# A change to a kernel

A Trainium2 kernel in raw Bass. Each change is traced through the code before it is run; then its result is given, and at the end why.

## The inputs

From the reference program:

~~~python
kernel_name = 'mk_cond_resid_d2_seqx_r8_15dd5c'
~~~

The reference program's inputs, by name, type and shape:

~~~text
x: float32 [128, 32, 512]
itok_B_0_2: int32 [128]
itok_B_78_3631: int32 [128]
L0_cond_W: float32 [512, 512]
L0_cond_lora_A: float32 [5, 512, 32]
L0_cond_lora_B_w: float32 [512, 32]
L1_cond_log_dt: float32 [32]
L1_cond_C: float32 [32, 64, 2]
L1_cond_log_A_real: float32 [32, 64]
L1_cond_A_imag: float32 [32, 64]
L1_cond_D: float32 [32]
~~~

## The kernel

This version passes the check below. Parts that the changes do not touch are left out, as marked.

~~~python
from contextlib import ExitStack
import math
import concourse.bass as bass
from concourse import mybir
F32 = mybir.dt.float32
F32R = mybir.dt.float32r
BF16 = mybir.dt.bfloat16
I32 = mybir.dt.int32
ALU = mybir.AluOpType
ACT = mybir.ActivationFunctionType
P = 128
H = 32
L = 512
CH = L // P
NLAB = 5
RANK = 32
LOW = (NLAB - 1) * RANK
LORA_SCALING = 0.5
NST = 64
LB = 32
LA = L // LB
HG = P // LA
NG = H // HG
PADK = P + L
GH = 4
GROUPS = H // GH
HALF = L // 2
RAW, TR, XR, LEAD = 4, 5, 4, 3
WARM = 7
ACT_KGEN, DVE_KGEN, PE_KGEN = 3, 3, 5
PAIRS = (4, 6)
FIRST = PAIRS[0]
ROUND = 1.5 * 2.0 ** 23
LN2_HI = 0.693145751953125
LN2_LO = 1.42860682030941723e-6
def conditioned_residual(nc, xt, idx, wt, a_lab, ab, log_dt, ssm, d_skip, out):
    ctx = ExitStack()
    with ctx:
        def sb(name, shape, dt=F32):
            return ctx.enter_context(nc.sbuf_tensor(name, shape, dt))
        def ps(name, shape):
            return ctx.enter_context(nc.psum_tensor(name, shape, F32))
        def sem(name):
            return ctx.enter_context(nc.semaphore(name))
        x_all = sb("x_all", [P, H, L])
# ... lines 46 to 60 left out
        with ExitStack() as starting:
            a_raw = starting.enter_context(nc.sbuf_tensor("a_raw", [P, CH, NLAB, RANK], F32))
            a_diff = starting.enter_context(nc.sbuf_tensor("a_diff", [P, CH, LOW], F32))
            ab_raw = starting.enter_context(nc.sbuf_tensor("ab_raw", [P, P + L], F32))
            warm = starting.enter_context(nc.sbuf_tensor("warm", [P, L], BF16))
            idx_i = starting.enter_context(nc.sbuf_tensor("idx_i", [P, 2, P], I32))
# ... lines 67 to 95 left out
        NQ, NP = H * LB, H * LA
        Q_AT, U_AT, V_AT, S_AT = 0, NQ, NQ + NP, NQ + 2 * NP
        zeros = sb("zeros", [H, P])
        with ExitStack() as early:
            phase = early.enter_context(nc.sbuf_tensor("phase", [P, NQ + 2 * NP + 2 * H], F32))
            fac_hi = early.enter_context(nc.sbuf_tensor("fac_hi", [P, NQ + NP], F32R))
            fac_lo = early.enter_context(nc.sbuf_tensor("fac_lo", [P, NQ + NP], F32R))
# ... lines 103 to 106 left out
        with ExitStack() as early:
            whole = early.enter_context(nc.sbuf_tensor("whole", [P, NQ + 2 * NP + 2 * H], F32))
            mag = early.enter_context(nc.sbuf_tensor("mag", [P, NQ + NP], F32))
# ... lines 110 to 112 left out
        k_pad = nc.dram_tensor("k_pad", (H, PADK), F32).ap()
# ... lines 114 to 119 left out
        x0_load = [sem(f"x0_load{c}") for c in range(CH)]
        x_load = [sem(f"x_load{g}") for g in range(1, GROUPS)]
        w_load = [sem(f"w_load{c}") for c in range(CH)]
        a_load = sem("a_load")
# ... lines 124 to 176 left out
        x_sum = sem("x_sum")
        op_hi_done = sem("op_hi_done")
        op_lo_done = sem("op_lo_done")
        x11_lo_done = sem("x11_lo_done")
        m_done = sem("m_done")
        alpha_read = sem("alpha_read")
        mixed = sem("mixed")
        xs_hi_done = sem("xs_hi_done")
        xs_lo_done = sem("xs_lo_done")
        t_hi_done = sem("t_hi_done")
        t_lo_done = sem("t_lo_done")
        y2_done = sem("y2_done")
        o_done = sem("o_done")
        block = ctx.enter_context(nc.Block())
        def f32(ap):
            return ap.bitcast(F32)
        def chunk_order(g):
            return (2, 3, 0, 1) if g == 0 else (0, 1, 2, 3)
        def y_bank(g, d):
            return k_pst[:, d, :] if g == 1 and d < 2 else y_ps[:, d, :]
        def cols(c):
            return slice(c * P, (c + 1) * P)
        def heads_of(g):
            return slice(GH * g, GH * g + GH)
        def buf_of(g):
            return slice(GH * (g % 2), GH * (g % 2) + GH)
        def split_count(g):
            return CH + 2 * g
        def w_parts(c):
            return ((1, slice(0, HALF)), (2, slice(HALF, L))) if c == 0 else ((c + 2, slice(0, L)),)
        LAST = H - 1
        fst, snd = slice(0, HALF), slice(HALF, L)
        w11, w12 = w_raw[:, 0:2, fst], w_raw[:, 2:4, fst]
        w21, w22 = w_raw[:, 0:2, snd], w_raw[:, 2:4, snd]
        s_raw = [w22, w11, w21, w12]
        s_high = [s_hi[:, 0, :, :], s_hi[:, 1, :, :], s_hi[:, 2, :, :], w_hi[:, 0:2, snd]]
        s_low = [s_lo[:, 0, :, :], s_lo[:, 1, :, :], s_lo[:, 2, :, :], w_lo[:, 0:2, snd]]
        def raw_of(i, name):
            heads = heads_of(PAIRS[i] + (name in ("T3", "X12", "X22", "T2")))
            return x_all[:, heads, fst if name in ("X11", "T1", "X12", "T3") else snd]
        def in_ring(t, at):
            return t[:, at:at + 2, :].rearrange("p s (h c) -> p (s h) c", c=HALF)
        buf_a, buf_b = buf_of(0), buf_of(1)
        place = {"R0": (in_ring(xs_hi, 0), in_ring(xs_lo, 0)), "R1": (in_ring(xs_hi, 2), in_ring(xs_lo, 2)),
                 "E": (xe_hi[:], xe_lo[:]),
                 "A0": (x_hi[:, buf_a, fst], x_lo[:, buf_a, fst]), "A1": (x_hi[:, buf_a, snd], x_lo[:, buf_a, snd]),
                 "B0": (x_hi[:, buf_b, fst], x_lo[:, buf_b, fst]), "B1": (x_hi[:, buf_b, snd], x_lo[:, buf_b, snd])}
        follows = {"X11": "X11", "X22": "T2", "X21": "T1", "T3": "T3", "T2": "X21", "T4": "X22", "T1": "T4"}
        places = [{"X11": "R0", "X21": "R1", "X22": "E", "T3": "A0", "T2": "A1", "T4": "B0", "T1": "B1"}]
        for _ in PAIRS[1:]:
            places.append({name: places[-1][follows[name]] for name in follows})
        def hi_of(i, name):
            return place[places[i][name]][0]
        def lo_of(i, name):
            return place[places[i][name]][1]
        op_order = ("X11", "X21", "X22", "T3", "T2", "T4", "T1")
        sum_order = ("T1", "T3", "T2", "T4")
        m_order = ("M1", "M6", "M5", "M7", "M2", "M3", "M4")
        mix_order = ("U2", "U3", "C22", "C12", "C21")
        used_by = {"X11": "M1", "X21": "M2", "X22": "M3", "T4": "M4", "T1": "M5", "T2": "M6", "T3": "M7"}
        def hi_at(i, name):
            return 7 * i + op_order.index(name) + 1
        def lo_at(i, name):
            return 6 * i + op_order.index(name)
        def sum_at(i, name):
            return 4 * i + sum_order.index(name) + 1
        def m_at(i, name, banks=2):
            return 14 * i + 2 * m_order.index(name) + banks
        def mix_at(i, name, banks=2):
            return 10 * i + 2 * mix_order.index(name) + banks
        def ring_user(at):
            i = len(PAIRS) - 1
            return m_at(i, next(used_by[name] for name in used_by if places[i][name] == at))
        alpha = [k_pst[:, 0, :], k_pst[:, 1, :]]
        beta = [y_ps[:, 0, :], y_ps[:, 1, :]]
        gamma = [y_ps[:, 2, :], y_ps[:, 3, :]]
        @block.sync
        def _(sp):
            def load_x(g):
                sp.dma_start(x_all[:, heads_of(g), :], xt[:, heads_of(g), :]).then_inc(x_load[g - 1], 16)
            sp.dma_start(ab_raw[:], ab).then_inc(ab_load, 16)
            for c in range(CH):
                sp.dma_start(x_all[:, 0:GH, cols(c)], xt[:, 0:GH, cols(c)]).then_inc(x0_load[c], 16)
            for half in range(2):
                rows = slice(NST * half, NST * half + NST)
                sp.dma_start(logs[rows, 1, :], ssm[:, 0, :]).then_inc(prm_load, 16)
                sp.dma_start(prm[rows, :, :], ssm[:, 1:4, :]).then_inc(prm_load, 16)
            sp.dma_start(logs[:, 0, :], log_dt.rearrange("(o h) -> o h", o=1).broadcast_to([P, H]))\
                .then_inc(prm_load, 16)
            sp.dma_start(d_all[:], d_skip.rearrange("(o h) -> o h", o=1).broadcast_to([P, H])).then_inc(prm_load, 16)
            load_x(1)
            sp.dma_start(idx_i[:], idx.rearrange("(o t) b -> o t b", o=1).broadcast_to([P, 2, P])).then_inc(idx_load, 16)
            for g in range(2, GROUPS):
                load_x(g)
            sp.wait_ge(consts, 3)
            sp.dma_start(k_pad[:, L:PADK], zeros[:]).then_inc(zeros_stored, 16)
            sp.wait_ge(k_out, 1)
            for j in range(HG):
                rows = k_pad[j:H:HG, 0:L].rearrange("g (a b) -> a g b", b=LB)
                sp.dma_start(rows, k_sb[LA * j:LA * j + LA, :, LB * j:LB * j + LB]).then_inc(k_stored, 16)
            sp.wait_ge(k_stored, 16 * HG)
            sp.wait_ge(zeros_stored, 16)
            def load_t(k):
                if k >= RAW:
                    sp.wait_ge(t_lo_done, k - RAW + 1)
                window = bass.AP(k_pad.tensor, k * PADK, [[1, P], [1, L]])
                sp.dma_start(t_raw[:, k % RAW, :], window).then_inc(t_load[k % RAW], 16)
            sp.wait_ge(s_lo_done, 4)
            AHEAD = RAW + TR - 2
# ... lines 286 to 298 left out
        def _(pool):
            own = [0]
            def step(ins):
                own[0] += 1
                ins.then_inc(pool_own, 1)
                pool.wait_ge(pool_own, own[0])
            g = nc.gpsimd
            for i, (tile, one) in enumerate(((ident, 1.0), (ident2, 2.0))):
                g.memset(tile[:], 0.0).then_inc(ident_zero, 1)
                pool.wait_ge(ident_zero, i + 1)
                g.affine_select(out=tile[:], in_=tile[:], compare_op=ALU.not_equal, fill=one, base=0,
                                pattern=[[-1, P]], channel_multiplier=1).then_inc(consts, 1)
# ... lines 311 to 324 left out
            step(g.memset(sign[NST:P, :], -1.0))
            pool.wait_ge(prm_load, 16 * 6)
            def ts(o, i, s1, s2, op0, op1):
                step(g.tensor_scalar(o, i, s1, s2, op0, op1))
            def tt(o, a, b, op):
                step(g.tensor_tensor(o, a, b, op))
            ts(d_all[:], d_all[:], 1.0, 1.0, ALU.add, ALU.mult)
            step(g.affine_select(out=d_at[:].rearrange("p (n j) -> p n j", j=HG),
                                 in_=d_all[:].rearrange("p (n j) -> p n j", j=HG), compare_op=ALU.is_equal, fill=0.0,
                                 base=-(LA - 1), pattern=[[0, NG], [-LA, HG]], channel_multiplier=1))
            ts(logs[:], logs[:], -87.0, 88.0, ALU.max, ALU.min)
            ts(e_k[:], logs[:], 1.0 / math.log(2.0), ROUND, ALU.mult, ALU.add)
            ts(e_k[:], e_k[:], 1.0, -ROUND, ALU.mult, ALU.add)
            ts(e_p[:], e_k[:], -LN2_HI, 0.0, ALU.mult, ALU.add)
            tt(e_r[:], logs[:], e_p[:], ALU.add)
            ts(e_p[:], e_k[:], -LN2_LO, 0.0, ALU.mult, ALU.add)
            tt(e_r[:], e_r[:], e_p[:], ALU.add)
            ts(e_p[:], e_r[:], 1.0 / math.factorial(7), 1.0 / math.factorial(6), ALU.mult, ALU.add)
            for n in range(5, -1, -1):
                tt(e_p[:], e_p[:], e_r[:], ALU.mult)
                ts(e_p[:], e_p[:], 1.0, 1.0 / math.factorial(n), ALU.mult, ALU.add)
            ts(e_i[:], e_k[:], 127.0, float(2 ** 23), ALU.add, ALU.mult)
            tt(ex[:], e_p[:], e_i[:].bitcast(F32), ALU.mult)
            dt, neg_re = ex[:, 0, :], ex[:, 1, :]
            a_im, c_re, c_im = prm[:, 0, :], prm[:, 1, :], prm[:, 2, :]
            tt(re_dta[:], dt, neg_re, ALU.mult)
            ts(re_dta[:], re_dta[:], -1.0, 0.0, ALU.mult, ALU.add)
            ts(half_a[:], re_dta[:], 0.5, 0.0, ALU.mult, ALU.add)
            tt(turns[:], a_im, dt, ALU.mult)
            ts(turns[:], turns[:], 1.0 / (2.0 * math.pi), 0.0, ALU.mult, ALU.add)
            g.nop().then_inc(k_base, 1)
            pool.wait_ge(w_hi_done, CH + 1)
            pool.wait_ge(w_lo_done, CH)
            g.tensor_tensor(w22, w21, w22, ALU.add).then_inc(s_sum, 1)
            pool.wait_ge(s_sum, 1)
            g.tensor_tensor(w21, w21, w11, ALU.subtract).then_inc(s_sum, 1)
            pool.wait_ge(s_sum, 2)
            g.tensor_tensor(w11, w22, w11, ALU.subtract).then_inc(s_sum, 1)
            pool.wait_ge(s_sum, 3)
            g.tensor_tensor(w12, w12, w11, ALU.subtract).then_inc(s_sum, 1)
            def split_s_lo(n):
                pool.wait_ge(s_hi_done, n + 1)
                g.tensor_tensor(s_low[n], s_raw[n], f32(s_high[n]), ALU.subtract).then_inc(s_lo_done, 1)
            def sums(i):
                x11, x12, x21, x22 = [raw_of(i, name) for name in ("X11", "X12", "X21", "X22")]
                pool.wait_ge(op_hi_done, hi_at(i, "X11"))
                g.tensor_tensor(lo_of(i, "X11"), x11, f32(hi_of(i, "X11")), ALU.subtract).then_inc(x11_lo_done, 1)
                pool.wait_ge(x_load[PAIRS[i]], 16)
                pool.wait_ge(x11_lo_done, i + 1)
                g.tensor_tensor(x11, x12, x11, ALU.subtract).then_inc(x_sum, 1)
                pool.wait_ge(x_sum, sum_at(i, "T1"))
                g.tensor_tensor(x12, x12, x22, ALU.subtract).then_inc(x_sum, 1)
                pool.wait_ge(x_sum, sum_at(i, "T3"))
                pool.wait_ge(op_lo_done, lo_at(i, "X22"))
                g.tensor_tensor(x22, x22, x11, ALU.subtract).then_inc(x_sum, 1)
                pool.wait_ge(x_sum, sum_at(i, "T2"))
                g.tensor_tensor(x21, x21, x22, ALU.subtract).then_inc(x_sum, 1)
            sums(0)
            pool.wait_ge(k_args, 1)
            for n in range(3):
                split_s_lo(n)
            pool.wait_ge(k_funcs, 3)
            tanh, sin_half, sin_one = half_a[:], phase[:, S_AT:S_AT + H], phase[:, S_AT + H:]
            T = [tmp[:, i, :] for i in range(12)]
            tt(T[0], neg_re, neg_re, ALU.mult)
            tt(T[1], a_im, a_im, ALU.mult)
            tt(T[0], T[0], T[1], ALU.add)
            ts(T[1], tanh, -1.0, 1.0, ALU.mult, ALU.add)
            own[0] += 1
            g.tensor_tensor(T[2], T[0], T[1], ALU.mult).then_inc(pool_own, 1)
            pool.wait_ge(pool_own, own[0])
            g.nop().then_inc(k_den, 1)
            ts(T[3], tanh, 1.0, 0.0, ALU.add, ALU.add)
            tt(T[4], sin_half, sin_half, ALU.mult)
            tt(T[4], T[4], T[3], ALU.mult)
            tt(T[4], tanh, T[4], ALU.subtract)
            ts(T[4], T[4], 2.0, 0.0, ALU.mult, ALU.add)
            tt(T[5], T[3], sin_one, ALU.mult)
            tt(T[6], T[5], a_im, ALU.mult)
            tt(T[7], T[4], neg_re, ALU.mult)
            tt(T[6], T[6], T[7], ALU.subtract)
            tt(T[7], T[5], neg_re, ALU.mult)
            tt(T[8], T[4], a_im, ALU.mult)
            tt(T[7], T[7], T[8], ALU.add)
            tt(T[8], c_re, T[6], ALU.mult)
            tt(T[9], c_im, T[7], ALU.mult)
            tt(T[9], T[8], T[9], ALU.add)
            tt(T[8], c_re, T[7], ALU.mult)
            tt(T[10], c_im, T[6], ALU.mult)
            tt(T[10], T[8], T[10], ALU.subtract)
            pool.wait_ge(k_recip, 1)
            ts(recip[:], recip[:], 2.0, 0.0, ALU.mult, ALU.add)
            tt(T[9], T[9], recip[:], ALU.mult)
            ts(T[9], T[9], sign[:], 1.0, ALU.mult, ALU.mult)
            tt(T[10], T[10], recip[:], ALU.mult)
            g.nop().then_inc(k_gains, 1)
            split_s_lo(3)
            for i in range(1, len(PAIRS)):
                sums(i)
            pool.wait_ge(k_copied, 1)
            at_zero = k_sb[:].rearrange("p n (j b) -> p n j b", b=LB)[:, :, :, LB - 1]
            g.tensor_tensor(at_zero, at_zero, d_at[:].rearrange("p (n j) -> p n j", j=HG), ALU.add).then_inc(k_out, 1)
            for k in range(H):
                pool.wait_ge(t_hi_done, k + 1)
                if k >= TR:
                    pool.wait_ge(y2_done, k - TR + 1)
                g.tensor_tensor(t_lo[:, k % TR, :], t_raw[:, k % RAW, ::-1], f32(t_hi[:, k % TR, :]),
                                ALU.subtract).then_inc(t_lo_done, 1)
        @block.scalar
        def _(act):
            s = nc.scalar
            def load_w(c):
                act.dma_start(w_raw[:, c, :], wt[cols(c), :]).then_inc(w_load[c], 16)
            def split_chunk_hi(c):
                act.wait_ge(x0_load[c], 16)
                s.copy(x_hi[:, 0:GH, cols(c)], x_all[:, 0:GH, cols(c)]).then_inc(x_hi_done, 1)
                for n, o in w_parts(c):
                    act.wait_ge(w_sum, n)
                    s.copy(w_hi[:, c, o], w_raw[:, c, o]).then_inc(w_hi_done, 1)
# ... lines 444 to 452 left out
            def split_x_hi(g, pair):
                act.wait_ge(x_load[g - 1], 16)
                if g >= 2:
                    act.wait_ge(x_used, g - 1)
                b, h = GH * (g % 2) + 2 * pair, GH * g + 2 * pair
                s.copy(x_hi[:, b:b + 2, :], x_all[:, h:h + 2, :]).then_inc(x_hi_done, 1)
            def stack_low(g):
                act.wait_ge(low_read, (NLAB - 1) * (g + 1))
                if g - 2 >= FIRST:
                    act.wait_ge(m_done, m_at((g - 2 - FIRST) // 2, "M4" if g in PAIRS else "M3"))
                elif g >= 2:
                    act.wait_ge(y_done, CH * (g - 1))
                sel = low_sel[:].rearrange("r h b -> r (h b)")
                s.copy(low_stack[0:RANK, g % 2, :], sel).then_inc(lowst_hi, 1)
                s.copy(low_stack[2 * RANK:3 * RANK, g % 2, :], sel).then_inc(lowst_hi2, 1)
            def evict(g, i):
                act.wait_ge(y_done, CH * g + i + 1)
                d = chunk_order(g)[i]
                s.copy(x_all[:, heads_of(g), cols(d)], y_bank(g, d).rearrange("p (h b) -> p h b", b=P))\
                    .then_inc(y_read, 1)
            def split_xs_hi(h):
                if h < GH * FIRST:
                    act.wait_ge(y_read, CH * (h // GH + 1))
                else:
                    i = (h // GH - FIRST) // 2
                    act.wait_ge(alpha_read, 4 * i + 4)
                    act.wait_ge(mixed, mix_at(i, "C21"))
                if h < XR:
                    act.wait_ge(m_done, ring_user("R0" if h < 2 else "R1"))
                else:
                    act.wait_ge(y2_done, h - XR + 1)
                s.copy(xs_hi[:, h % XR, :], x_all[:, h, :]).then_inc(xs_hi_done, 1)
            def split_t_hi(k):
                act.wait_ge(t_load[k % RAW], 16 * (k // RAW + 1))
                if k >= TR:
                    act.wait_ge(y2_done, k - TR + 1)
                s.copy(t_hi[:, k % TR, :], t_raw[:, k % RAW, ::-1]).then_inc(t_hi_done, 1)
            def ahead(h):
                if h + LEAD < H:
                    split_t_hi(h + LEAD)
                    split_xs_hi(h + LEAD)
            def split_op_hi(i, name):
                if name in sum_order:
                    act.wait_ge(x_sum, sum_at(i, name))
                if i > 0:
                    act.wait_ge(m_done, m_at(i - 1, used_by[follows[name]]))
                elif name in sum_order:
                    act.wait_ge(x_used, FIRST - (name in ("T3", "T2")))
                s.copy(hi_of(i, name), raw_of(i, name)).then_inc(op_hi_done, 1)
            def k_functions():
                act.wait_ge(k_args, 1)
                s.activation(half_a[:], half_a[:], ACT.Tanh).then_inc(k_funcs, 1)
                s.activation(mag[:], mag[:], ACT.Exp).then_inc(k_funcs, 1)
                s.activation(phase[:], phase[:], ACT.Sin, scale=2.0 * math.pi).then_inc(k_funcs, 1)
            def k_factors_hi():
                act.wait_ge(k_factors, 1)
                s.copy(fac_hi[:], phase[:, 0:NQ + NP]).then_inc(k_fac_hi, 1)
            def copy_k():
                act.wait_ge(k_product, 1)
                s.copy(k_sb[:], k_ps).then_inc(k_copied, 1)
            for g in range(FIRST):
                if g == 0:
                    split_x_hi(1, 0)
                    split_x_hi(1, 1)
                elif 1 < g < FIRST - 1:
                    split_x_hi(g + 1, 0)
                    split_x_hi(g + 1, 1)
                if g == 2:
                    for n in range(3):
                        act.wait_ge(s_sum, 4)
                        s.copy(s_high[n], s_raw[n]).then_inc(s_hi_done, 1)
                    act.wait_ge(x_load[FIRST - 1], 16)
                    split_op_hi(0, "X11")
                    split_op_hi(0, "X21")
                    act.wait_ge(a_summed, 1)
                    s.copy(a_sum_hi[:], a_sum).then_inc(a_sum_hi_done, 1)
                    act.wait_ge(b_diffed, 1)
                    s.mul(b_diff[:], ab_raw[0:3 * RANK, P:P + HALF], LORA_SCALING).then_inc(b_diff_hi_done, 1)
                if g == FIRST - 1:
                    split_op_hi(0, "T3")
                    split_op_hi(0, "T2")
                if g != 1:
                    stack_low(g)
                if g == 2:
                    act.wait_ge(x_load[FIRST], 16)
                    act.wait_ge(a_sum_lo_done, 1)
                    act.wait_ge(b_diff_lo_done, 1)
                    split_op_hi(0, "X22")
                if g == 0:
                    split_x_hi(2, 0)
                    split_x_hi(2, 1)
                    stack_low(1)
                evict(g, 0)
                evict(g, 1)
                if g == ACT_KGEN:
                    k_functions()
                if g == PE_KGEN:
                    k_factors_hi()
                evict(g, 2)
                if g == PE_KGEN:
                    copy_k()
                evict(g, 3)
            for i, g in enumerate(PAIRS):
                heads_a = heads_of(g)
                split_op_hi(i, "T4")
                split_op_hi(i, "T1")
                if i == 0:
                    s.copy(s_high[3], s_raw[3]).then_inc(s_hi_done, 1)
                if g == PE_KGEN + 1 and i > 0:
                    copy_k()
                stack_low(g)
                act.wait_ge(op_lo_done, lo_at(i, "T4"))
                for d in range(2):
                    act.wait_ge(m_done, m_at(i, "M1", d + 1))
                    s.copy(x_all[:, heads_a, cols(2 + d)], alpha[d].rearrange("p (h b) -> p h b", b=P))\
                        .then_inc(alpha_read, 1)
                stack_low(g + 1)
                if i + 1 < len(PAIRS):
                    act.wait_ge(x_load[g + 2], 16)
                    split_op_hi(i + 1, "X11")
                if g == PE_KGEN - 1:
                    k_factors_hi()
                if i + 1 == len(PAIRS):
                    for h in range(LEAD):
                        split_t_hi(h)
                        if h < 2:
                            split_xs_hi(h)
                act.wait_ge(op_lo_done, lo_at(i, "T1"))
                for d in range(2):
                    act.wait_ge(m_done, m_at(i, "M2", d + 1))
                    s.copy(x_all[:, heads_a, cols(d)], alpha[d].rearrange("p (h b) -> p h b", b=P))\
                        .then_inc(alpha_read, 1)
                if i + 1 < len(PAIRS):
                    act.wait_ge(x_load[g + 1], 16)
                    for name in ("X21", "X22", "T3", "T2"):
                        split_op_hi(i + 1, name)
            for h in range(2, LEAD):
                split_xs_hi(h)
            for h in range(H):
                ahead(h)
        @block.tensor
        def _(pe):
            mm = nc.tensor.matmul
            pe.wait_ge(warm_zero, 1)
            for _ in range(WARM):
                mm(low_ps[:, 0, :], warm[:, 0:P], warm[:], start=True, stop=True)
            pe.wait_ge(consts, 2)
            for c in range(CH):
                mm(fold_ps[c][:, cols(c)], ident[:], ident2[:], start=True, stop=False, skip_group_check=True)
            pe.wait_ge(ab_load, 16)
            for c in range(CH):
                r = slice(RANK * c, RANK * c + RANK)
                mm(fold_ps[c], ab_raw[r, 0:P], ab_raw[r, P:P + L], start=False, stop=True,
                   skip_group_check=True).then_inc(folded, 1)
            def moving(t, g, c):
                return t[:, buf_of(g), cols(c)]
            def by_head(o):
                return o.rearrange("p (h b) -> p h b", b=P)
            def low(g, c):
                o = by_head(low_ps[:, g % 2, :])
                mm(o, a_hi[:, c, :], moving(x_hi, g, c), start=(c == 0), stop=False)
                mm(o, a_lo[:, c, :], moving(x_hi, g, c), start=False, stop=False)
                return mm(o, a_hi[:, c, :], moving(x_lo, g, c), start=False, stop=(c == CH - 1))
            def base(g, d, c):
                o = by_head(y_bank(g, d))
                mm(o, w_hi[:, c, cols(d)], moving(x_hi, g, c), start=(c == 0), stop=False, skip_group_check=True)
                mm(o, w_lo[:, c, cols(d)], moving(x_hi, g, c), start=False, stop=False, skip_group_check=True)
                return mm(o, w_hi[:, c, cols(d)], moving(x_lo, g, c), start=False, stop=False, skip_group_check=True)
            def times_b(g, d):
                pe.wait_ge(lowst_hi2, g + 1)
                pe.wait_ge(lowst_lo, g + 1)
                mm(y_bank(g, d), b_stack[:, cols(d)], low_stack[:, g % 2, :], start=False, stop=True,
                   skip_group_check=True).then_inc(y_done, 1)
            def chunk(c):
                pe.wait_ge(x_hi_done, c + 1)
                for d in range(CH):
                    if c > 0 or d % 2 == 0:
                        pe.wait_ge(w_hi_done, c + 2 if c > 0 else d // 2 + 1)
                    mm(by_head(y_ps[:, d, :]), w_hi[:, c, cols(d)], moving(x_hi, 0, c), start=(c == 0), stop=False,
                       skip_group_check=True)
                pe.wait_ge(x_lo_done, c + 1)
                for d in range(CH):
                    mm(by_head(y_ps[:, d, :]), w_hi[:, c, cols(d)], moving(x_lo, 0, c), start=False, stop=False,
                       skip_group_check=True)
                pe.wait_ge(w_lo_done, c + 1)
                for d in range(CH):
                    last = mm(by_head(y_ps[:, d, :]), w_lo[:, c, cols(d)], moving(x_hi, 0, c), start=False, stop=False,
                              skip_group_check=True)
                return last
            def low_group(g):
                pe.wait_ge(x_hi_done, split_count(g))
                pe.wait_ge(x_lo_done, split_count(g))
                if g >= 2:
                    pe.wait_ge(low_read, (NLAB - 1) * (g - 1))
                for c in range(CH):
                    last = low(g, c)
                last.then_inc(low_done, 1)
            def base_of(g, d):
                if g == 2 and d < 2:
                    pe.wait_ge(y_read, chunk_order(0).index(d) + 1)
                elif g == 1 and d >= 2:
                    pe.wait_ge(y_read, chunk_order(0).index(d) + 1)
                elif g > 1:
                    pe.wait_ge(y_read, CH * (g - 1) + d + 1)
                for c in range(CH):
                    last = base(g, d, c)
                return last
            def k_matmuls():
                pe.wait_ge(k_fac_hi, 1)
                pe.wait_ge(k_fac_lo, 1)
                pe.wait_ge(y_read, CH + 2)
                for n in range(NG):
                    o = k_ps[:, n, :]
                    rows = slice(NQ + n * HG * LA, NQ + (n + 1) * HG * LA)
                    at = slice(n * HG * LB, (n + 1) * HG * LB)
                    mm(o, fac_hi[:, rows], fac_hi[:, at], start=True, stop=False, skip_group_check=True)
                    mm(o, fac_lo[:, rows], fac_hi[:, at], start=False, stop=False, skip_group_check=True)
                    last = mm(o, fac_hi[:, rows], fac_lo[:, at], start=False, stop=True, skip_group_check=True)
                last.then_inc(k_product, 1)
            def blocks(o, h, lag, first, n, ends):
                b, u = h % XR, h % TR
                x = slice((first - lag) * P, (first - lag + n) * P)
                mm(o, t_hi[:, u, cols(lag)], xs_hi[:, b, x], start=(lag == 0), stop=False, skip_group_check=True)
                mm(o, t_lo[:, u, cols(lag)], xs_hi[:, b, x], start=False, stop=False, skip_group_check=True)
                return mm(o, t_hi[:, u, cols(lag)], xs_lo[:, b, x], start=False, stop=ends, skip_group_check=True)
            def wait_head(h):
                pe.wait_ge(xs_hi_done, h + 1)
                pe.wait_ge(xs_lo_done, h + 1)
                pe.wait_ge(t_hi_done, h + 1)
                pe.wait_ge(t_lo_done, h + 1)
                if h >= 2:
                    pe.wait_ge(o_done, h - 1)
            def pass2(h):
                wait_head(h)
                o, b, u = y2_ps[h % 2], h % XR, h % TR
                near, far = cols(0), cols(CH - 1)
                for t, x in ((t_hi, xs_hi), (t_lo, xs_hi), (t_hi, xs_lo)):
                    mm(o, t[:, u, near], x[:, b, :], start=(t is t_hi and x is xs_hi), stop=False, skip_group_check=True)
                    mm(o[:, far], t[:, u, far], x[:, b, near], start=False, stop=False, skip_group_check=True)
                for lag in (1, 2):
                    last = blocks(o[:, lag * P:L], h, lag, lag, CH - lag, lag == 2)
                last.then_inc(y2_done, 1)
# ... lines 695 to 729 left out
            def three(o, wh, wl, x, xl, start, stop):
                mm(o, wh, x, start=start, stop=False, skip_group_check=True)
                mm(o, wl, x, start=False, stop=False, skip_group_check=True)
                return mm(o, wh, xl, start=False, stop=stop, skip_group_check=True)
            def low_of(g, first, stop, wh, wl, i, name):
                o = by_head(low_ps[:, g % 2, :])
                for c in range(2):
                    last = three(o, wh[:, c, :], wl[:, c, :], hi_of(i, name)[:, :, cols(c)],
                                 lo_of(i, name)[:, :, cols(c)], first and c == 0, stop and c == 1)
                return last
            def product(o, d, wh, wl, i, name, start):
                for c in range(2):
                    last = three(by_head(o[d]), wh[:, c, cols(d)], wl[:, c, cols(d)], hi_of(i, name)[:, :, cols(c)],
                                 lo_of(i, name)[:, :, cols(c)], start and c == 0, False)
                return last
            def plus_b(o, d, b, g):
                return mm(o[d], b, low_stack[:, g % 2, :], start=False, stop=True, skip_group_check=True)
            def wait_op(i, name):
                pe.wait_ge(op_hi_done, hi_at(i, name))
                if name != "X11":
                    pe.wait_ge(op_lo_done, lo_at(i, name))
            def wait_low(g):
                pe.wait_ge(lowst_hi2, g + 1)
                pe.wait_ge(lowst_lo, g + 1)
# ... lines 754 to 756 left out
            def pair(i):
                g = PAIRS[i]
                pe.wait_ge(x11_lo_done, i + 1)
                wait_op(i, "X21")
                pe.wait_ge(low_read, (NLAB - 1) * (g - 1))
                low_of(g, True, False, a_hi[:, 0:2, :], a_lo[:, 0:2, :], i, "X11")
                low_of(g, False, True, a_hi[:, 2:4, :], a_lo[:, 2:4, :], i, "X21").then_inc(low_done, 1)
                wait_op(i, "X22")
                if i == 0:
                    pe.wait_ge(a_sum_hi_done, 1)
                    pe.wait_ge(a_sum_lo_done, 1)
                pe.wait_ge(low_read, (NLAB - 1) * g)
                low_of(g + 1, True, False, a_sum_hi[:], a_sum_lo[:], i, "X22")
                wait_op(i, "T3")
                low_of(g + 1, False, True, a_hi[:, 0:2, :], a_lo[:, 0:2, :], i, "T3").then_inc(low_done, 1)
                if g == PE_KGEN + 1:
                    pe.wait_ge(k_copied, 1)
# ... lines 774 to 777 left out
                for d in range(2):
                    product(alpha, d, w11_hi, w11_lo, i, "X11", True).then_inc(m_done, 1)
                wait_op(i, "T2")
                pe.wait_ge(s_hi_done, 3)
                pe.wait_ge(s_lo_done, 3)
                for d in range(2):
                    if i > 0:
                        pe.wait_ge(mixed, mix_at(i - 1, "C21", d + 1))
                    else:
                        pe.wait_ge(y_read, CH * (FIRST - 1) + d + 1)
                    product(beta, d, s_high[1], s_low[1], i, "T2", True).then_inc(m_done, 1)
                wait_op(i, "T1")
                for d in range(2):
                    if i > 0:
                        pe.wait_ge(mixed, mix_at(i - 1, "C12", d + 1))
                    else:
                        pe.wait_ge(y_read, CH * (FIRST - 1) + d + 3)
                    product(gamma, d, s_high[0], s_low[0], i, "T1", True)
                    if d == 0:
                        wait_low(g + 1)
                    plus_b(gamma, d, b_stack[:, cols(2 + d)], g + 1).then_inc(m_done, 1)
                for d in range(2):
                    pe.wait_ge(mixed, mix_at(i, "U2", d + 1))
                    product(beta, d, s_high[2], s_low[2], i, "T3", False).then_inc(m_done, 1)
                for d in range(2):
                    pe.wait_ge(alpha_read, 4 * i + d + 1)
                    product(alpha, d, w12_hi, w12_lo, i, "X21", False)
                    plus_b(alpha, d, b_stack[:, cols(d)], g).then_inc(m_done, 1)
                if i == 0:
# ... lines 807 to 810 left out
                for d in range(2):
                    pe.wait_ge(mixed, mix_at(i, "C22", d + 1))
                    product(gamma, d, s_high[3], s_low[3], i, "X22", False)
                    plus_b(gamma, d, b_diff[:, cols(d)], g + 1).then_inc(m_done, 1)
                for d in range(2):
                    pe.wait_ge(mixed, mix_at(i, "U3", d + 1))
                    product(beta, d, w22_hi, w22_lo, i, "T4", False)
                    plus_b(beta, d, b_stack[:, cols(2 + d)], g).then_inc(m_done, 1)
            for i in range(len(PAIRS)):
                pair(i)
                if PAIRS[i] == PE_KGEN - 1:
                    pe.wait_ge(alpha_read, 4 * i + 4)
                    k_matmuls()
            for h in range(LAST):
                if h < 2:
                    pe.wait_ge(alpha_read, 4 * len(PAIRS) - 1 + h)
                pass2(h)
            wait_head(LAST)
# ... lines 829 to 837 left out
        def _(dve):
            v = nc.vector
            own = [0]
            def step(ins):
                own[0] += 1
                ins.then_inc(dve_own, 1)
                dve.wait_ge(dve_own, own[0])
            def split_chunk(c):
                dve.wait_ge(folded, c + 1)
                dve.wait_ge(w_load[c], 16)
                for _, o in w_parts(c):
                    v.scalar_tensor_tensor(w_raw[:, c, o], fold_ps[c][:, o], LORA_SCALING, w_raw[:, c, o],
                                           ALU.mult, ALU.add).then_inc(w_sum, 1)
                dve.wait_ge(x_hi_done, c + 1)
                v.tensor_tensor(x_lo[:, 0:GH, cols(c)], x_all[:, 0:GH, cols(c)],
                                f32(x_hi[:, 0:GH, cols(c)]), ALU.subtract).then_inc(x_lo_done, 1)
                dve.wait_ge(w_hi_done, c + 2)
                v.tensor_tensor(w_lo[:, c, :], w_raw[:, c, :], f32(w_hi[:, c, :]), ALU.subtract)\
                    .then_inc(w_lo_done, 1)
# ... lines 857 to 883 left out
            def split_x_lo(g, pair):
                dve.wait_ge(x_hi_done, split_count(g - 1) + pair + 1)
                b, h = GH * (g % 2) + 2 * pair, GH * g + 2 * pair
                v.tensor_tensor(x_lo[:, b:b + 2, :], x_all[:, h:h + 2, :], f32(x_hi[:, b:b + 2, :]),
                                ALU.subtract).then_inc(x_lo_done, 1)
            def select_low(g):
# ... lines 890 to 902 left out
                v.tensor_tensor(low_stack[mid, g % 2, :], low_sel[:].rearrange("r h b -> r (h b)"),
                                f32(low_stack[0:RANK, g % 2, :]), ALU.subtract).then_inc(lowst_lo, 1)
            def split_xs_lo(h):
                dve.wait_ge(xs_hi_done, h + 1)
                v.tensor_tensor(xs_lo[:, h % XR, :], x_all[:, h, :], f32(xs_hi[:, h % XR, :]),
                                ALU.subtract).then_inc(xs_lo_done, 1)
            def ts(o, i, s1, s2, op0, op1):
                step(v.tensor_scalar(o, i, s1, s2, op0, op1))
            def tt(o, a, b, op):
                step(v.tensor_tensor(o, a, b, op))
            def outer(o, col, ramp, n):
                tt(o.rearrange("p (h n) -> p h n", n=n), col.unsqueeze(2).to_broadcast([P, H, n]),
                   ramp.unsqueeze(1).to_broadcast([P, H, n]), ALU.mult)
            def k_phases():
                dve.wait_ge(k_base, 1)
                outer(phase[:, Q_AT:U_AT], turns[:], ramp_b[:], LB)
                outer(phase[:, U_AT:V_AT], turns[:], ramp_a[:], LA)
                ts(phase[:, V_AT:S_AT], phase[:, U_AT:V_AT], shift[:, 1:2], 1.0, ALU.add, ALU.mult)
                ts(phase[:, Q_AT:V_AT], phase[:, Q_AT:V_AT], shift[:, 0:1], 1.0, ALU.add, ALU.mult)
                ts(phase[:, S_AT:S_AT + H], turns[:], 0.5, 0.0, ALU.mult, ALU.add)
                ts(phase[:, S_AT + H:], turns[:], 1.0, 0.0, ALU.mult, ALU.add)
            def k_wraps():
                ts(whole[:], phase[:], 1.0, ROUND, ALU.mult, ALU.add)
                ts(whole[:], whole[:], 1.0, -ROUND, ALU.mult, ALU.add)
                tt(phase[:], phase[:], whole[:], ALU.subtract)
                outer(mag[:, 0:NQ], re_dta[:], ramp_b[:], LB)
                own[0] += 1
                v.tensor_tensor(mag[:, NQ:NQ + NP].rearrange("p (h n) -> p h n", n=LA),
                                re_dta[:].unsqueeze(2).to_broadcast([P, H, LA]),
                                ramp_a[:].unsqueeze(1).to_broadcast([P, H, LA]), ALU.mult).then_inc(dve_own, 1)
                dve.wait_ge(dve_own, own[0])
                v.nop().then_inc(k_args, 1)
            def k_reciprocal():
                dve.wait_ge(k_den, 1)
                v.reciprocal(recip[:], tmp[:, 2, :]).then_inc(k_recip, 1)
            def k_scale():
                dve.wait_ge(k_gains, 1)
                q, cu, cv = phase[:, Q_AT:U_AT], phase[:, U_AT:V_AT], phase[:, V_AT:S_AT]
                def by_head(o, col):
                    o = o.rearrange("p (h n) -> p h n", n=LA)
                    tt(o, o, col.unsqueeze(2).to_broadcast([P, H, LA]), ALU.mult)
                tt(q, q, mag[:, 0:NQ], ALU.mult)
                tt(cu, cu, mag[:, NQ:NQ + NP], ALU.mult)
                tt(cv, cv, mag[:, NQ:NQ + NP], ALU.mult)
                by_head(cu, tmp[:, 9, :])
                by_head(cv, tmp[:, 10, :])
                v.tensor_tensor(cu, cu, cv, ALU.add).then_inc(k_factors, 1)
            mask = len_mask[:].rearrange("p d b -> p (d b)")
            def merge(h):
                if h + LEAD < H:
                    split_xs_lo(h + LEAD)
                dve.wait_ge(y2_done, h + 1)
                v.copy_predicated(x_all[:, h, :], mask, y2_ps[h % 2]).then_inc(o_done, 1)
            def split_op_lo(i, name):
                dve.wait_ge(op_hi_done, hi_at(i, name))
                v.tensor_tensor(lo_of(i, name), raw_of(i, name), f32(hi_of(i, name)), ALU.subtract)\
                    .then_inc(op_lo_done, 1)
            def k_factors_lo():
                dve.wait_ge(k_fac_hi, 1)
                v.tensor_tensor(fac_lo[:], phase[:, 0:NQ + NP], f32(fac_hi[:]), ALU.subtract).then_inc(k_fac_lo, 1)
            def length_mask():
                for d in range(CH):
                    step(v.tensor_scalar(len_mask[:, d, :], len_f, l_iota[:, d:d + 1], None, ALU.is_gt))
            for g in range(FIRST):
                if g == 0:
                    split_x_lo(1, 0)
                    split_x_lo(1, 1)
                select_low(g)
                if g == 1:
                    split_x_lo(2, 1)
                elif 1 < g < FIRST - 1:
                    split_x_lo(g + 1, 0)
                    split_x_lo(g + 1, 1)
                if g == 1:
                    k_phases()
                if g == 2:
                    split_op_lo(0, "X21")
                    dve.wait_ge(a_sum_hi_done, 1)
                    v.tensor_tensor(a_sum_lo[:], a_sum, f32(a_sum_hi[:]), ALU.subtract).then_inc(a_sum_lo_done, 1)
                    dve.wait_ge(b_diff_hi_done, 1)
                    v.scalar_tensor_tensor(b_diff[lo, :], ab_raw[lo, P:P + HALF], LORA_SCALING, f32(b_diff[lo, :]),
                                           ALU.mult, ALU.subtract).then_inc(b_diff_lo_done, 1)
                    k_wraps()
                    split_op_lo(0, "X22")
                if g == DVE_KGEN:
                    k_reciprocal()
                if g == DVE_KGEN + 1:
                    k_scale()
                if g == PE_KGEN:
                    k_factors_lo()
                    length_mask()
                if g == FIRST - 1:
                    split_op_lo(0, "T3")
                    split_op_lo(0, "T2")
            for i, g in enumerate(PAIRS):
                a, b = heads_of(g), heads_of(g + 1)
                def mix(d, o, p, bank, m):
                    dve.wait_ge(m_done, m_at(i, m, d + 1))
                    v.tensor_tensor(o, p, bank[d].rearrange("p (h b) -> p h b", b=P), ALU.add).then_inc(mixed, 1)
                split_op_lo(i, "T4")
                split_op_lo(i, "T1")
                select_low(g)
                select_low(g + 1)
                for d in range(2):
                    dve.wait_ge(alpha_read, 4 * i + d + 1)
                    mix(d, x_all[:, b, cols(d)], x_all[:, a, cols(2 + d)], beta, "M6")
                if g == PE_KGEN - 1:
                    k_scale()
                for d in range(2):
                    mix(d, x_all[:, b, cols(2 + d)], x_all[:, a, cols(2 + d)], beta, "M7")
                for d in range(2):
                    dve.wait_ge(mixed, mix_at(i, "U3", d + 1))
                    u3 = x_all[:, b, cols(2 + d)]
                    mix(d, u3, u3, gamma, "M5")
                if g == PE_KGEN - 1:
                    k_factors_lo()
                    length_mask()
                if i + 1 < len(PAIRS):
                    split_op_lo(i + 1, "X21")
                    split_op_lo(i + 1, "X22")
                else:
                    for h in range(2):
                        split_xs_lo(h)
                for d in range(2):
                    u2 = x_all[:, b, cols(d)]
                    mix(d, u2, u2, gamma, "M3")
                if i + 1 < len(PAIRS):
                    split_op_lo(i + 1, "T3")
                for d in range(2):
                    m1 = x_all[:, a, cols(2 + d)]
                    mix(d, m1, m1, beta, "M4")
                if i + 1 < len(PAIRS):
                    split_op_lo(i + 1, "T2")
            for h in range(2, LEAD):
                split_xs_lo(h)
            for h in range(LAST):
                merge(h)
            for n, c in enumerate((slice(HALF, L), slice(0, HALF))):
                dve.wait_ge(y2_done, H + n)
                v.copy_predicated(x_all[:, LAST, c], mask[:, c], y2_ps[1 - n][:, c]).then_inc(o_done, 1)
def kernel(x, itok_B_0_2, itok_B_78_3631, L0_cond_W, L0_cond_lora_A, L0_cond_lora_B_w,
           L1_cond_log_dt, L1_cond_C, L1_cond_log_A_real, L1_cond_A_imag, L1_cond_D):
    import numpy as np
    import concourse.bacc as bacc
    from concourse.bass_utils import run_bass_kernel_spmd
    C = np.asarray(L1_cond_C)
    ssm = np.stack([np.asarray(L1_cond_log_A_real).T, np.asarray(L1_cond_A_imag).T,
                    C[:, :, 0].T, C[:, :, 1].T], axis=1)
    A = np.asarray(L0_cond_lora_A)
    arrays = {
        "xt": np.asarray(x).reshape(P, H, CH, P).transpose(3, 1, 2, 0).reshape(P, H, L),
        "idx": np.stack([np.asarray(itok_B_0_2), np.asarray(itok_B_78_3631)], axis=0),
        "wt": np.asarray(L0_cond_W).T,
        "a_lab": A.reshape(NLAB, CH, P, RANK).transpose(2, 1, 0, 3),
        "ab": np.concatenate([A[0].reshape(CH, P, RANK).transpose(0, 2, 1).reshape(CH * RANK, P),
                              np.tile(np.asarray(L0_cond_lora_B_w).T, (CH, 1))], axis=1),
        "log_dt": np.asarray(L1_cond_log_dt),
        "ssm": ssm,
        "d_skip": np.asarray(L1_cond_D),
    }
    arrays = {"in_" + k: np.ascontiguousarray(v) for k, v in arrays.items()}
    nc = bacc.Bacc("TRN2", target_bir_lowering=False, num_devices=1)
    args = [nc.dram_tensor(k, v.shape, mybir.dt.from_np(v.dtype), kind="ExternalInput").ap()
            for k, v in arrays.items()]
    out = nc.dram_tensor("out_0", (P, H, L), F32, kind="ExternalOutput").ap()
    conditioned_residual(nc, *args, out)
    r = run_bass_kernel_spmd(nc, [arrays], core_ids=[0])
    return np.ascontiguousarray(r.results[0]["out_0"].reshape(P, H, CH, P).transpose(3, 1, 2, 0).reshape(P, H, L))
~~~

## The check

Each version is built for the chip and then run in the instruction-level simulator with its race detector on. The run must end, and the outputs must be finite and agree with the reference within bounds. A version can fail by a data race, a semaphore race, a deadlock, NaN or inf, wrong values, a read of memory that it has not written, or a refusal by the build. The simulator fills memory that was never written with NaN and refuses most reads of bytes that still belong to an earlier tile.

## Change 1, to the kernel above

~~~diff
--- before.py
+++ after.py
@@ -229,7 +229,7 @@
             return place[places[i][name]][0]
         def lo_of(i, name):
             return place[places[i][name]][1]
-        op_order = ("X11", "X21", "X22", "T3", "T2", "T4", "T1")
+        op_order = ("X11", "X22", "X21", "T3", "T2", "T4", "T1")
         sum_order = ("T1", "T3", "T2", "T4")
         m_order = ("M1", "M6", "M5", "M7", "M2", "M3", "M4")
         mix_order = ("U2", "U3", "C22", "C12", "C21")
@@ -378,6 +378,7 @@
                 pool.wait_ge(op_lo_done, lo_at(i, "X22"))
                 g.tensor_tensor(x22, x22, x11, ALU.subtract).then_inc(x_sum, 1)
                 pool.wait_ge(x_sum, sum_at(i, "T2"))
+                pool.wait_ge(op_lo_done, lo_at(i, "X21"))
                 g.tensor_tensor(x21, x21, x22, ALU.subtract).then_inc(x_sum, 1)
             sums(0)
             pool.wait_ge(k_args, 1)
@@ -523,7 +524,6 @@
                         s.copy(s_high[n], s_raw[n]).then_inc(s_hi_done, 1)
                     act.wait_ge(x_load[FIRST - 1], 16)
                     split_op_hi(0, "X11")
-                    split_op_hi(0, "X21")
                     act.wait_ge(a_summed, 1)
                     s.copy(a_sum_hi[:], a_sum).then_inc(a_sum_hi_done, 1)
                     act.wait_ge(b_diffed, 1)
@@ -538,6 +538,7 @@
                     act.wait_ge(a_sum_lo_done, 1)
                     act.wait_ge(b_diff_lo_done, 1)
                     split_op_hi(0, "X22")
+                    split_op_hi(0, "X21")
                 if g == 0:
                     split_x_hi(2, 0)
                     split_x_hi(2, 1)
@@ -568,10 +569,14 @@
                         .then_inc(alpha_read, 1)
                 stack_low(g + 1)
                 if i + 1 < len(PAIRS):
+                    act.wait_ge(x_load[g + 1], 16)
                     act.wait_ge(x_load[g + 2], 16)
-                    split_op_hi(i + 1, "X11")
+                    for name in ("X11", "X22", "X21"):
+                        split_op_hi(i + 1, name)
                 if g == PE_KGEN - 1:
                     k_factors_hi()
+                if i + 1 < len(PAIRS):
+                    split_op_hi(i + 1, "T3")
                 if i + 1 == len(PAIRS):
                     for h in range(LEAD):
                         split_t_hi(h)
@@ -583,9 +588,7 @@
                     s.copy(x_all[:, heads_a, cols(d)], alpha[d].rearrange("p (h b) -> p h b", b=P))\
                         .then_inc(alpha_read, 1)
                 if i + 1 < len(PAIRS):
-                    act.wait_ge(x_load[g + 1], 16)
-                    for name in ("X21", "X22", "T3", "T2"):
-                        split_op_hi(i + 1, name)
+                    split_op_hi(i + 1, "T2")
             for h in range(2, LEAD):
                 split_xs_hi(h)
             for h in range(H):
@@ -976,21 +979,20 @@
                 if g == 1:
                     k_phases()
                 if g == 2:
-                    split_op_lo(0, "X21")
                     dve.wait_ge(a_sum_hi_done, 1)
                     v.tensor_tensor(a_sum_lo[:], a_sum, f32(a_sum_hi[:]), ALU.subtract).then_inc(a_sum_lo_done, 1)
                     dve.wait_ge(b_diff_hi_done, 1)
                     v.scalar_tensor_tensor(b_diff[lo, :], ab_raw[lo, P:P + HALF], LORA_SCALING, f32(b_diff[lo, :]),
                                            ALU.mult, ALU.subtract).then_inc(b_diff_lo_done, 1)
+                    split_op_lo(0, "X22")
+                    split_op_lo(0, "X21")
                     k_wraps()
-                    split_op_lo(0, "X22")
                 if g == DVE_KGEN:
                     k_reciprocal()
                 if g == DVE_KGEN + 1:
                     k_scale()
                 if g == PE_KGEN:
                     k_factors_lo()
-                    length_mask()
                 if g == FIRST - 1:
                     split_op_lo(0, "T3")
                     split_op_lo(0, "T2")
@@ -1014,20 +1016,18 @@
                     dve.wait_ge(mixed, mix_at(i, "U3", d + 1))
                     u3 = x_all[:, b, cols(2 + d)]
                     mix(d, u3, u3, gamma, "M5")
+                if i + 1 < len(PAIRS):
+                    for name in ("X22", "X21", "T3"):
+                        split_op_lo(i + 1, name)
+                else:
+                    length_mask()
+                    for h in range(2):
+                        split_xs_lo(h)
                 if g == PE_KGEN - 1:
                     k_factors_lo()
-                    length_mask()
-                if i + 1 < len(PAIRS):
-                    split_op_lo(i + 1, "X21")
-                    split_op_lo(i + 1, "X22")
-                else:
-                    for h in range(2):
-                        split_xs_lo(h)
                 for d in range(2):
                     u2 = x_all[:, b, cols(d)]
                     mix(d, u2, u2, gamma, "M3")
-                if i + 1 < len(PAIRS):
-                    split_op_lo(i + 1, "T3")
                 for d in range(2):
                     m1 = x_all[:, a, cols(2 + d)]
                     mix(d, m1, m1, beta, "M4")
~~~

### Trace

1. The hunks in the diff's order:
- `op_order` swaps X21 and X22, so every `hi_at` and `lo_at` for those names moves.
- Pool `sums` gains a wait on `op_lo_done` for X21 before it writes x21.
- ACT, g == 2: the X21 hi split moves from after X11 to after X22.
- ACT pair loop: X11, X22, X21 of pair 1 come after `stack_low(g + 1)`, T3 after `k_factors_hi`, T2 after the M2 alpha copies. The `x_load[g + 1]` wait moves up.
- DVE, g == 2: X22 lo then X21 lo, both before `k_wraps`. The `length_mask` call under g == PE_KGEN goes.
- DVE pair loop: X22, X21, T3 lo after the M5 mixes. `length_mask` moves to the last pair, before the first `split_xs_lo` calls. `k_factors_lo` follows these.

2. Counts. `hi_at`: X11 7i+1, X22 7i+2, X21 7i+3, T3 7i+4, T2 7i+5, T4 7i+6, T1 7i+7. `lo_at`: X22 6i+1, X21 6i+2, T3 6i+3, T2 6i+4, T4 6i+5, T1 6i+6.
- ACT pair 0 issues X11, X22, X21 (g=2), T3, T2 (g=3), T4, T1: 1 to 7. Pair 1: X11, X22, X21, T3, T2, then T4, T1: 8 to 14.
- DVE pair 0: X22, X21, T3, T2, T4, T1: 1 to 6. Pair 1: X22, X21, T3, T2, T4, T1: 7 to 12.

Both streams match `op_order`, and each semaphore has one incrementing engine in the printed lines. No wait is satisfied by the wrong operand.

3. Can Pool overwrite raw data still being split? `g.tensor_tensor(x22, x22, x11, ...)` follows `lo_at(i, "X22")` = 1 or 7; DVE's X22 lo itself followed X22 hi. X21 lo now comes after X22 lo, so the old wait would not cover x21. The added `pool.wait_ge(op_lo_done, lo_at(i, "X21"))` requires 2 or 8 before `g.tensor_tensor(x21, x21, x22, ...)`, and X21 lo waited for X21 hi. x11 is protected by `x11_lo_done`; x12 is read only as T3 after x_sum 2 or 6. The added line closes this.

4. Loads. X21(0) reads group 4, under `x_load[FIRST - 1]`. X22(0) reads group 5, under `x_load[FIRST]`. For pair 1, `x_load[5]` and `x_load[6]` (groups 6 and 7) are both awaited before X11, X22 and X21. Pool reads group 7 after its own `x_load[PAIRS[i]]` wait.

5. Destination reuse for pair 1, with m_done totals M1=2, M6=4, M5=6, M7=8, M2=10, M3=12, M4=14:
- X11 to R0 waits M1 (2).
- X22 to A1, formerly T2, waits M6 (4).
- X21 to B1, formerly T1, waits M5 (6).
- T3 to A0 waits M7 (8).
- T2 to R1, formerly X21, waits M2 (10).
- T4 to E waits M3; T1 to B0 waits M4.

The `low_of` reads of pair 0 precede M1 in PE program order, and the Trainium skill says matmuls complete in program order, so m_done covers them. The old lo halves were written before those matmuls through `wait_op`, X11's through `x11_lo_done`. New lo halves wait for the new hi halves, thus also for m_done. No early overwrite is found.

6. Can the new g=2 order lock? ACT does X11, a_sum_hi, b_diff hi, `stack_low(2)`, then waits `a_sum_lo_done` and `b_diff_lo_done`, then X22, X21. DVE does select_low(2), x_lo of group 3, a_sum_lo, b_diff_lo, and only then waits op_hi 2 and 3. DVE no longer needs X21 hi before a_sum_lo; had that stayed, it would be a cycle. Pool reaches its `k_args` wait after sums(0), whose op_lo 1 and 2 precede `k_wraps` on DVE. Every arrow points backwards in queue order.

7. Does the earlier X22 lo write memory that `k_wraps` uses? E lo is `xe_lo`, whose allocation is left out, while `whole` and `mag` are in a released scope. `xe_hi` and `xe_lo` take 4*256*4 = 4096 bytes each, 8192 in all. The `starting` scope holds 2560 + 2048 + 2560 + 1024 + 1024 = 9216 bytes, and ACT's waits on a_sum_lo and b_diff_lo before X22 fit an overlay of that scope. DVE still reads `a_sum` and `ab_raw` before X22 lo. An overlay of `whole` cannot be excluded from the printed lines, but nothing printed shows one. R1's lo half was already written before `k_wraps`.

8. Pair loop, i=0, for a cycle. ACT, after both alpha copies (alpha_read 2) and `stack_low(5)`, waits M1, M6, M5. PE's M6 needs T2(0) and y_read; M5 needs T1(0) and wait_low(5), all earlier on ACT and DVE (select_low partly left out). ACT then waits `k_factors`: DVE runs `k_scale` after the U2 mixes, which need M6 and alpha_read 2. Its k_gains comes from Pool before split_s_lo(3), independent of pair 1. ACT's T3 then waits x_sum 6 and M7. Pool sums(1) gives x_sum 5 and 6 with no op_lo need; M7 needs U2 mixed. Satisfied.

9. DVE side: U3 mixes (M7), C22 mixes (M5, M7 already done), then lo X22, X21, T3 of pair 1. T3 lo waits op_hi 11, which ACT reaches after k_factors_hi without needing alpha M2 or M3. DVE then does k_factors_lo with k_fac_hi already set, then the M3 mixes. PE meanwhile does M2 under alpha_read, M3 under C22, M4 under U3. ACT's M2 copies need op_lo 6 and m_done 9, 10. T2(1) waits x_sum 7, which needs op_lo 7: issued. T2 lo is after the M4 mixes, and nothing in pair 0 needs it. After pair 0, `k_matmuls` waits alpha_read 4 and both factor halves, all produced. For pair 1, T4 waits x_sum 8, backed by op_lo 8. `copy_k` then releases PE's `k_copied` wait. No cycle.

10. PE's low for group 6 needs X11 and X21: op_hi 10, op_lo 8. Group 7 needs X22 (9, 7) then T3 (11, 9). All arrive before pair 1's M1. The same waits in pair 0 are 3, 2 and 2, 1, satisfied at g=2, then 4, 3 for T3, satisfied at g=3. PE lines 695 to 729 are left out.

11. `length_mask` runs once, at i=1, before `merge(0)`. Its steps each wait `dve_own`, so `mask` is visible before `copy_predicated`. Its removed g == PE_KGEN call never ran, as FIRST = 4 and PE_KGEN = 5. The inputs `len_f` and `l_iota` must live until pair 1; their allocations are left out, and no printed line rewrites them.

12. Weighing. The riskiest new access is Pool's x21 write, closed by the new lo_at X21 wait; next is A1/B1 reuse, closed by M6 and M5. The residue is hidden aliasing of `xe_lo` with `whole`, or of the mask's inputs. The forecast is that the version passes.

Verdict before the run: it passes the check (chance of passing: 83 in 100).

### Result

The version passed the check. It also gave the right result on a Trainium2 chip.

## Why change 1 passed

A near version failed with a data race:

~~~text
RaceCondition: Single-core race (core 0)
WRITE(x_all) without proper synchronization with prior op READ(x_all) which is DVE instruction #55, but this WRITE is only synchronized with DVE instructions through #54.
Prior Instruction I-2238 : DVE TensorTensor wait:S[op_hi_done]>=3 out=[dt.float32r@xs_lo_set+1024:[[2048, 128], [1, 1024]]] in=[dt.float32@x_all_set+8448:[[16384, 128], [512, 4], [1, 256]], dt.float32@xs_hi_set+1024:[[2048, 128], [1, 1024]]] op=AluOpType.subtract  update:S[op_lo_done]++1
[cut]
~~~

From that version to this one:

~~~diff
--- before.py
+++ after.py
@@ -379,4 +379,5 @@
                 g.tensor_tensor(x22, x22, x11, ALU.subtract).then_inc(x_sum, 1)
                 pool.wait_ge(x_sum, sum_at(i, "T2"))
+                pool.wait_ge(op_lo_done, lo_at(i, "X21"))
                 g.tensor_tensor(x21, x21, x22, ALU.subtract).then_inc(x_sum, 1)
             sums(0)
~~~

The change could most easily break where Pool overwrites x21 in place in `x_all` while DVE still subtracts from the raw values.

In the old `op_order`, `lo_at(i, "X21")` was 6i+1 and `lo_at(i, "X22")` was 6i+2. DVE issued the two splits in that order, so Pool's wait for X22 covered the X21 read too. The swap makes X22 6i+1 and X21 6i+2, and DVE now splits X22 first. The X22 wait therefore passes with the X21 read still open. `pool.wait_ge(op_lo_done, lo_at(i, "X21"))` asks for 2 or 8 before `g.tensor_tensor(x21, x21, x22, ALU.subtract)`.

The near version lacks only that line. Its message names I-2238, a DVE subtract waiting for `op_hi_done` 3. It reads `x_all` from 8448 = 16·512 + 256, which is heads 16 to 19, second half: X21 of pair 0. The message does not print the write instruction, but Pool's x21 subtract is the likely one. DVE #55 is this read, and #54, as far as the write was ordered, is likely X22's split.

The deciding rule comes from the code and the message: an in-place write must be ordered after the last reader on another engine has finished, here by a wait for that reader's count.

The trace in hindsight. Step 3 decided it: it found that the old wait would not cover x21 and named the added line. The near version's message confirms this for pair 0; pair 1 has the same shape, with 7 against 8.

Step 3 has one false aside: "x12 is read only as T3". Pool also reads the raw x12 in `g.tensor_tensor(x11, x12, x11, ALU.subtract)`, and the wait for `sum_at(i, "T1")`, 1 or 5, orders that read before x12 is overwritten. The counts in steps 2, 5, 8, 9 and 10 recount correctly.

Steps 7, 8, 10 and 11 touch left-out lines. The pass leaves no fault from aliasing of `xe_lo` or of the mask's inputs in the simulator, and the correct chip result agrees. The cycle in step 6, had X21's split stayed early on DVE, is not run.

To carry over. When a change reorders in-order work counted by one semaphore, recompute what each existing wait covers: a wait for one operand may have silently protected an earlier one, which then needs its own wait before it is overwritten in place.
